# A change to a kernel

A Trainium2 kernel in raw Bass. Each change is traced through the code before it is run; then its result is given, and at the end why.

## The inputs

From the reference program:

~~~python
kernel_name = 'mk_xattn_ffn_d2_seqx_r8_7acc7f'
~~~

The reference program's inputs, by name, type and shape:

~~~text
x: float32 [8, 256, 128]
ctx_1024: float32 [8, 256, 128]
mask_Bx16xS2_ik1: int32 [8, 16, 256]
L0_xattn_Wq: float32 [128, 128]
L0_xattn_bq: float32 [128]
L0_xattn_Wk: float32 [128, 128]
L0_xattn_bk: float32 [128]
L0_xattn_Wv: float32 [128, 128]
L0_xattn_bv: float32 [128]
L0_ffn_W_router: float32 [128, 8]
L0_ffn_b_router: float32 [8]
L0_ffn_W1: float32 [8, 128, 512]
L0_ffn_b1: float32 [8, 512]
L0_ffn_W2: float32 [8, 512, 128]
L0_ffn_b2: float32 [8, 128]
L1_xattn_w_q: float32 [1024, 128]
L1_xattn_w_k: float32 [1024, 128]
L1_xattn_w_v: float32 [1024, 128]
L1_xattn_w_o: float32 [128, 1024]
L1_ffn_W_gate: float32 [128, 8]
L1_ffn_Wg: float32 [8, 128, 352]
L1_ffn_Wu: float32 [8, 128, 352]
L1_ffn_Wd: float32 [8, 352, 128]
~~~

## The kernel

This version passes the check below. Parts that the changes do not touch are left out, as marked.

~~~python
from contextlib import ExitStack
import numpy as np
import concourse.bass as bass
import concourse.mybir as mybir
from concourse.alu_op_type import AluOpType as ALU
F32, F32R, BF16 = mybir.dt.float32, mybir.dt.float32r, mybir.dt.bfloat16
I32, U32 = mybir.dt.int32, mybir.dt.uint32
ACT = mybir.ActivationFunctionType
AX = mybir.AxisListType.X
P = 128
B, S, D, H = 8, 256, 128, 16
QT = S // P
T = B * S
TT = T // P
# ... lines 15 to 19 left out
E, TOPK = 8, 2
# ... lines 21 to 77 left out
def program(nc, a, out):
    xs = [nc.dram_tensor(f"dispatch{n}", (ROWS, PAY), F32, kind="Internal").ap() for n in range(2)]
    yc = [nc.dram_tensor(f"results{n}", (TOPK * T, D), F32, kind="Internal").ap() for n in range(2)]
    with ExitStack() as ctx:
        def sb(name, shape, dt=F32):
            return ctx.enter_context(nc.sbuf_tensor(name, shape, dt))
        ps = ctx.enter_context(nc.psum_tensor("ps", [P, 8, 512], F32))
# ... lines 85 to 89 left out
        wr = sb("wr", [P, 2, E])
# ... lines 91 to 97 left out
        ct = sb("ct", [P, 2, S])
        work = sb("work", [P, 17408])
        pay = sb("pay", [P, 2, QT, TOPK, PAY])
        xnt = sb("xnt", [P, S])
# ... lines 102 to 111 left out
        top = sb("top", [P, TT, 8])
        topi = sb("topi", [P, QT, 8], U32)
        hot = sb("hot", [P, QT, TOPK, E], BF16)
        hots = sb("hots", [P, QT, E], BF16)
        seen = sb("seen", [P, 2, E], BF16)
# ... lines 117 to 120 left out
        hp = sb("hp", [P, QT, TOPK, E])
        sloti = sb("sloti", [P, 2, QT, TOPK], U32)
# ... lines 123 to 128 left out
        before = sb("before", [1, NTILE])
# ... lines 130 to 143 left out
        def cstb(name):
            return cb[:, slice(*_b[name])]
# ... lines 146 to 164 left out
        pt0 = work[:, 2048:6144].rearrange("p (h n) -> p h n", h=8)
        ot0 = work[:, 6144:8192].rearrange("p (r g n) -> p r g n", r=2, g=G)
        w1p = ra[:, :].rearrange("p (w l n) -> p w l n", w=3, l=2)
        qt1 = work[:, 0:4096].rearrange("p (r m n) -> p r m n", r=2, m=M1)
        kt1 = work[:, 4096:8192].rearrange("p (r m n) -> p r m n", r=2, m=M1)
        v1 = work[:, 8192:12288].rearrange("p (r t n) -> p r t n", r=2, t=QT)
        p1 = work[:, 12288:13824].rearrange("p (r h n) -> p r h n", r=2, h=2)
        pt1 = work[:, 13824:15360].rearrange("p (r h n) -> p r h n", r=2, h=2)
        ot1 = work[:, 15360:17408].rearrange("p (m n) -> p m n", m=M1)
        xt = work[:, 0:4 * PAY].rearrange("p (r n) -> p r n", r=4)
        he = work[:, 1024:2048].rearrange("p (r n) -> p r n", r=2)
        ht = work[:, 2048:3072].rearrange("p (r n) -> p r n", r=2)
        hb = work[:, 3072:4096].rearrange("p (r n) -> p r n", r=2)
        ye = work[:, 4096:4096 + 4 * D].rearrange("p (r n) -> p r n", r=4)
        sg = work[:, 5120:5120 + 2 * F1].rearrange("p (r n) -> p r n", r=2)
        yfin = work[:, 8192:12288].rearrange("p (c t d) -> p c t d", c=TOPK, t=TT)
        once = """consts_in bias_in xa_in xb_in wv_in wr_in wo_in b1_in b2_in mask_in
            st_in0 st_in1 wqk_in wqk_hi he_pad wqk_split wup_split st_split w2_in wd_in
            cb_ready mask_clear mask_ones mask_ready half_set v0_clear v0_ready bias_chain bias_ready blank_set blank_ready slots_blank0 slots_blank1
            qk_chi v_evac a_psum a_max mt_psum qm_ready b_psum b_exp ot_psum o_rec o_mul mx_clear seen_set
            s_psum s_max s_nb s_exp s_rec s_norm pt_psum pt_evac v1_evac op_psum wl_hi wl_split up_in0 up_in1 up_hi up_lo fin_in0 fin_in1 fin_in2 fin_in3 fin_one fin_sum out_done
            passed_sp passed_ve passed_po ln0_stats rs0_ready ve_chain rs0_var""".split()
        twice = dict(ctx_in0=64, ctx_in1=64, ctx_hi=B, ctx_split=B, ln_stats0=0, ln_stats1=4 * B, rs_chain0=0, rs_chain1=B, rs_ready0=0, rs_ready1=B, xn_ready=B, xt_psum=B, x_hi=B, x_split=B,
                     qk_psum=4 * B, qk_ready=4 * B, v_psum=B, pv_psum=4 * B, pv_evac=2 * B, x_add=B,
                     pay_ready=B, pay_dest=2 * B, pay_copy=B, t2_psum=B, t2_evac=B, lg_psum=B, top_done=2 * B, idx_done=2 * B,
                     hot_done=B, hots_done=B, seen_done=2 * (B - 1), diff_done=1, exp_done=1, wts_den=1, wts_one=1, wts_done=1, pfx_psum=B,
                     hp_done=B, slot_ready=B, sent0=256, sent1=256, table=17, table_ready=1, ends_ready=1,
# ... lines 192 to 196 left out
        def after(l, name, count):
            return s[name], count + l * twice[name]
# ... lines 199 to 201 left out
        def no(b):
            return 2 * b[0] + b[1]
        def par(b):
            return b[1] % 2
        def half(b):
            return b[0] + b[1] // 2
        def off(b, d):
            return (b[0], b[1] + d)
# ... lines 210 to 213 left out
        def pipeline(prologue, body, epilogue):
            prologue()
            for k in range(B):
                body((0, k), k < B - 1, k > 0)
            epilogue((0, B - 1))
        def pieces(b):
            q0 = {0: 0, 5: 4, 6: 8, 7: 12}.get(no(b)) if isinstance(b[0], int) else None
            return [] if q0 is None else list(range(q0, q0 + 4))
        def piece_parts(q):
# ... lines 223 to 228 stand in the diff
        def batches(body):
            for k in range(-1, B + 1):
                body((0, k))
# ... lines 232 to 236 left out
        def _(sp):
            sp.dma_start(x_sb[:, 0:4, :], a["x"][0:4 * P, :].rearrange("(t p) d -> p t d", p=P)).then_inc(s["xa_in"], 16)
            sp.dma_start(cf[:, :], a["cf"]).then_inc(s["consts_in"], 16)
            sp.dma_start(brow, a["brow"].to_broadcast([3, NB])).then_inc(s["bias_in"], 16)
            sp.dma_start(ct[:, 0, :], a["ctxT"][:, 0:S]).then_inc(s["ctx_in0"], 16)
            sp.dma_start(cbi[:, :], a["cb"]).then_inc(s["cb_ready"], 16)
            sp.dma_start(wv0[:, :], a["wv0"]).then_inc(s["wv_in"], 16)
            sp.dma_start(ct[:, 1, :], a["ctxT"][:, S:2 * S]).then_inc(s["ctx_in1"], 16)
            sp.dma_start(x_sb[:, 4:TT, :], a["x"][4 * P:T, :].rearrange("(t p) d -> p t d", p=P)).then_inc(s["xb_in"], 16)
            sp.dma_start(wr[:, 0, :], a["wr0"]).then_inc(s["wr_in"], 16)
            sp.dma_start(wr[:, 1, :], a["wr1"]).then_inc(s["wr_in"], 16)
            sp.dma_start(b1t[:, :, :], a["b1t"]).then_inc(s["b1_in"], 16)
            sp.dma_start(b2_bc[:, :], a["b2"].to_broadcast([P, E * D])).then_inc(s["b2_in"], 16)
            sp.dma_start(wo1[:, :, :], a["wo1"]).then_inc(s["wo_in"], 16)
            sp.wait_ge(s["blank_ready"], 1)
            for l in range(2):
                sp.dma_start(xs[l][ROWS - P:ROWS, :], blank[:, :]).then_inc(s[f"slots_blank{l}"], 16)
            sp.dma_start(w_dn[:, :], a["w2"]).then_inc(s["w2_in"], 16)
            def context(l, c):
                sp.wait_ge(*after(l, "v_psum", (no(c) - 1) * (4 if l else 1)))
                sp.wait_ge(*after(l, "ctx_split", no(c) - 1))
                sp.dma_start(ct[:, par(c), :], a["ctxT"][:, no(c) * S:(no(c) + 1) * S]).then_inc(s[f"ctx_in{par(c)}"], 16)
            for k in range(2, B):
                context(0, (0, k))
            def tiles(l):
                sp.wait_ge(*after(l, "ends_ready", 1))
                for e in range(E):
                    row = sp.value_load(ends_i[0:1, l, e:e + 1], min_val=e * REGION, max_val=e * REGION + T)
                    sp.dma_start(xs[l][bass.ds(row, P), :], blank[:, :]).then_inc(s[f"slots_blank{l}"], 16)
                sp.wait_ge(s[f"slots_blank{l}"], 16 * (1 + E))
                sp.wait_ge(*after(l, "table_ready", 1))
                sp.wait_ge(*after(l, "sent0", 16 * QT * TOPK * B // 2))
                sp.wait_ge(*after(l, "sent1", 16 * QT * TOPK * B // 2))
                for t in range(NTILE):
                    k = t % 4
                    if t >= 4:
                        sp.wait_ge(*after(l, "e_x", t - 3))
                        sp.wait_ge(*after(l, "e_dst", t - 3))
                    row = sp.value_load(tile_row[0:1, l, t:t + 1], min_val=0, max_val=ROWS - P)
                    sp.dma_start(xt[:, k, :], xs[l][bass.ds(row, P), :]).then_inc(s[f"xe_in{k}"], 16)
            def results(l, c):
                for ch in range(TOPK):
                    src = yc[l][ch * T + no(c) * S:ch * T + (no(c) + 1) * S, :].rearrange("(t p) d -> p t d", p=P)
                    sp.dma_start(ybuf[:, par(c), ch, :, :], src).then_inc(s[f"y_in{par(c)}"], 16)
# ... lines 281 to 291 stand in the diff
                results(0, (0, k))
                context(1, (0, k))
            tiles(1)
            all_out(1)
            for q in range(4):
                for ch in range(TOPK):
                    src = yc[1][ch * T + q * T // 4:ch * T + (q + 1) * T // 4, :].rearrange("(t p) d -> p t d", p=P)
                    sp.dma_start(yfin[:, ch, q * TT // 4:(q + 1) * TT // 4, :], src).then_inc(s[f"fin_in{q}"], 16)
        @block.tensor
        def _(pe):
            m = ps[:, 7, :]
            def transpose_x(l, c, free):
                if free:
                    pe.wait_ge(*free)
                pe.wait_ge(*after(l, "xn_ready", no(c) + 1))
                for t in range(QT):
                    tr = pe.transpose(m[:, t * P:(t + 1) * P], xn[:, par(c), t, :], ident)
                tr.then_inc(s["xt_psum"], 1)
            def project0(c, u):
                w, gp = 1 - u % 2, u // 2
                if u == 0:
                    pe.wait_ge(*after(0, "x_split", no(c) + 1))
                    pe.wait_ge(*after(0, "ctx_split", no(c) + 1))
# ... lines 315 to 322 left out
                for gi in range(2):
# ... lines 324 to 327 left out
                    mm = pe.matmul(o, sel[:, g * P:(g + 1) * P], maskb[:, no(c), :], start=False, stop=True)
                mm.then_inc(s["qk_psum"], 1)
            def values0(c):
                pe.wait_ge(*after(0, "qk_ready", 4 * no(c) + 3))
                for t in range(QT):
                    o = ps[:, 4, t * P:(t + 1) * P]
                    pe.matmul(o, ct[:, par(c), t * P:(t + 1) * P], wv0[:, :], start=True, stop=False)
                    mm = pe.matmul(o, cstb("ones"), cstb("bv"), start=False, stop=True)
                mm.then_inc(s["v_psum"], 1)
# ... lines 337 to 366 left out
            def mix0(b, g):
# ... lines 368 to 374 left out
                for t in range(QT):
                    for j in range(HB):
                        h = HB * g + j
                        mm = pe.matmul(ps[32 * j:32 * j + 32, 6, (g % 2) * S:(g % 2 + 1) * S], v0[:, par(b), t, h, :],
                                       pt0[:, h % 8, t * S:(t + 1) * S], start=(t == 0), stop=(t == QT - 1),
                                       skip_group_check=True)
                mm.then_inc(s["pv_psum"], 1)
# ... lines 382 to 387 left out
            def transpose_t2(l, b, free):
                if free:
                    pe.wait_ge(*free)
                pe.wait_ge(*after(l, "pay_ready", no(b) + 1))
                for t in range(QT):
                    tr = pe.transpose(m[:, t * P:(t + 1) * P], pay[:, par(b), t, 0, 0:D], ident)
                tr.then_inc(s["t2_psum"], 1)
            def logits(l, b, free):
                if free:
# ... lines 397 to 406 stand in the diff
                    pe.wait_ge(*free)
                pe.wait_ge(*after(l, "hots_done", no(b) + 1))
                if l == 0 and no(b) == 0:
                    pe.wait_ge(s["seen_set"], 1)
# ... lines 411 to 422 stand in the diff
                mm.then_inc(s["pfx_psum"], 1)
            pe.wait_ge(s["consts_in"], 16)
            def body0(b):
                c, c2, d = off(b, 1), off(b, 2), off(b, -1)
                for n in range(H):
                    scores0(b, c, n)
                    if n == 0 and ahead(b, 0):
                        need(pe, *after(0, "hp_done", no(b) - 1))
# ... lines 431 to 435 left out
                    if n == 2 and ahead(b, -1):
                        if ahead(b, 0):
                            pe.wait_ge(s["qm_ready"], 2 * no(b) + 2)
                        else:
                            pe.wait_ge(*after(0, "hp_done", no(d)))
# ... lines 441 to 448 left out
                    if n == 9 and ahead(b, 1):
                        if ahead(b, 2):
                            pe.wait_ge(*after(0, "x_split", no(c2) + 1))
# ... lines 452 to 475 left out
            def experts(l):
# ... lines 477 to 479 left out
                pe.wait_ge(*after(l, "hp_done", B))
# ... lines 481 to 484 left out
                for t in range(NTILE + 3):
# ... lines 486 to 494 left out
                    if 0 <= u < NTILE:
# ... lines 496 to 498 left out
                        for half_ in range(2 if l else 1):
                            bank = 1 + 2 * (u % 2) + half_ if l else 1 + u % 2
                            for n, (i, j) in enumerate(((0, 0), (1, 0), (0, 1))):
                                w = w_up[:, bass.ds(e[u] * (ff * (4 if l else 2)) + (2 * half_ + j) * ff, ff)]
                                mm = pe.matmul(ps[:, bank, 0:ff], ex[:, u % 2, i, :], w, start=(n == 0), stop=(n == 2))
                        mm.then_inc(s["e_h"], 1)
# ... lines 505 to 516 left out
                    if u >= 0:
# ... lines 518 to 522 left out
                        for k in range(cc):
                            mm = pe.matmul(ps[:, 7, 0:D], ht[:, u % 2, k * P:(k + 1) * P],
                                           w_dn[:, bass.ds(e[u] * (cc * D) + k * D, D)], start=(k == 0), stop=(k == cc - 1))
# ... lines 526 to 536 stand in the diff
                                       hl[:, par(c), w, j, :], start=(n == 0), stop=(n == 2))
                mm.then_inc(s["qk_psum"], 1)
            def project1_after(c, u, free):
                if free:
                    pe.wait_ge(*free)
# ... lines 542 to 548 stand in the diff
                mm.then_inc(s["v_psum"], 1)
            def scores1(b, pp, first):
                if pp == 0:
                    pe.wait_ge(*after(1, "qk_ready", 8 * no(b) + 8))
                if not (first and pp < 2):
                    pe.wait_ge(s["s_exp"], 8 * no(b) + pp - 1)
                banks = [ps[:, 2 * (pp % 2) + e, :] for e in range(2)]
                head = [slice(64 * e, 64 * e + 64) for e in range(2)]
                for e in range(2):
                    pe.matmul(banks[e][:, 0:3 * P].rearrange("p (c n) -> p c n", c=3)[:, 0:3:2, :], cstb("ident"),
                              cstb("causal").rearrange("p (c n) -> p c n", c=2), start=True, stop=True,
                              skip_group_check=True)
# ... lines 561 to 567 left out
            def turn1(b, pp, first):
                n = 8 * no(b) + pp
                pe.wait_ge(s["s_norm"], n + 1)
                if not (first and pp == 0):
                    pe.wait_ge(s["pt_evac"], n)
                for e in range(2):
                    for k in range(3):
                        tr = pe.transpose(ps[:, 4 + e, k * P:(k + 1) * P], p1[:, pp % 2, e, k * P:(k + 1) * P], ident)
                tr.then_inc(s["pt_psum"], 1)
            def mix1(b, pp, first):
# ... lines 578 to 587 left out
                for e in range(2):
                    mm = pe.matmul(ps[64 * e:64 * e + 64, 6, c0 + P:c0 + S],
                                   v1[:, par(b), 1, (2 * pp + e) * DK1:(2 * pp + e + 1) * DK1],
                                   pt1[:, pp % 2, e, S:3 * P], start=False, stop=True, skip_group_check=True)
                mm.then_inc(s["pv_psum"], 1)
            def output1(b, free):
                pe.wait_ge(*free)
                pe.wait_ge(*after(1, "pv_evac", 4 * no(b) + 4))
                for t in range(QT):
                    for k in range(M1):
                        mm = pe.matmul(m[:, t * P:(t + 1) * P], ot1[:, k, t * P:(t + 1) * P], wo1[:, k, :],
                                       start=(k == 0), stop=(k == M1 - 1))
                mm.then_inc(s["op_psum"], 1)
# ... lines 601 to 603 left out
            def qk(c, u):
                return after(1, "qk_ready", 8 * no(c) + u)
            def vv(c, n):
# ... lines 607 to 617 stand in the diff
                c, d, d2 = off(b, 1), off(b, -1), off(b, -2)
# ... lines 619 to 652 stand in the diff
                            project1_after(c, 7, qk(c, 7))
# ... lines 654 to 674 stand in the diff
        def _(act):
            act.dma_start(stage[:, 0, :], a["wqk"]).then_inc(s["wqk_in"], 16)
            act.dma_start(maskraw, a["mask"]).then_inc(s["mask_in"], 16)
            m = ps[:, 7, :]
            def x_high(l, c):
                act.wait_ge(*after(l, "xt_psum", no(c) + 1))
                act.activation(hl[:, par(c), 0, 0, :], m[:, 0:S], ACT.Copy).then_inc(s["x_hi"], 1)
# ... lines 682 to 687 left out
            def values_out0(c):
                act.wait_ge(*after(0, "v_psum", no(c) + 1))
# ... lines 690 to 702 left out
            def t2_out(l, b):
                act.wait_ge(*after(l, "t2_psum", no(b) + 1))
                act.activation(xnt[:, :], m[:, 0:S], ACT.Copy).then_inc(s["t2_evac"], 1)
# ... lines 706 to 773 left out
            for w in range(3):
                act.wait_ge(s[f"st_in{w % 2}"], 16 * (E // 2 + 1 + w // 2))
                act.activation(w1p[:, w, 0, :], stage[:, w % 2, :], ACT.Copy).then_inc(s["wl_hi"], 1)
# ... lines 777 to 783 stand in the diff
                act.wait_ge(*after(1, "v_psum", 4 * no(c) + n + 1))
                act.activation(v1[:, par(c), t, hf * 512:(hf + 1) * 512], ps[:, bank, :], ACT.Copy).then_inc(s["v1_evac"], 1)
            def load_piece(q):
# ... lines 787 to 791 left out
            def exps1(b, pp, first):
                n = 8 * no(b) + pp
                act.wait_ge(s["s_nb"], n + 1)
                if not (first and pp < 2):
                    act.wait_ge(s["pt_psum"], n - 1)
                    act.wait_ge(s["s_rec"], n - 1)
                for e in range(2):
                    bk = ps[:, 2 * (pp % 2) + e, :]
                    for t, cols in ((0, slice(0, P)), (1, slice(P, 3 * P))):
                        ac = act.activation(p1[:, pp % 2, e, cols], bk[:, cols], ACT.Exp, scale=SC1,
                                            bias=nb1[:, pp % 2, e, t:t + 1], accum_out=rs1[:, pp % 2, e, t:t + 1])
                ac.then_inc(s["s_exp"], 1)
            def take_out1(b, k, first=False):
                act.wait_ge(*after(1, "pv_psum", 8 * no(b) + 2 * k + 2))
                if k == 0 and not first:
                    act.wait_ge(s["op_psum"], no(b))
                act.activation(ot1[:, 2 * k:2 * k + 2, :], ps[:, 6, :].rearrange("p (k n) -> p k n", k=2),
# ... lines 809 to 841 stand in the diff
                        act.wait_ge(s[f"up_in{q % 2}"], 16 * (q // 2 + 1))
                        st, hi, _ = piece_parts(q)
                        act.activation(hi, st, ACT.Copy).then_inc(s["up_hi"], 1)
            def epilogue1(b):
                take_out1(b, 2)
                take_out1(b, 3)
                t2_out(1, b)
# ... lines 849 to 851 left out
            for q in range(4):
                act.wait_ge(s["fin_sum"], q + 1)
                dst = out[q * T // 4:(q + 1) * T // 4, :].rearrange("(t p) d -> p t d", p=P)
                act.dma_start(dst, x_sb[:, q * TT // 4:(q + 1) * TT // 4, :]).then_inc(s["out_done"], 16)
            act.wait_ge(s["out_done"], 64)
        @block.vector
        def _(ve):
# ... lines 859 to 890 left out
            def norm_out(l, b):
                if no(b) >= 2:
                    ve.wait_ge(*after(l, f"sent{par(b)}", 16 * QT * TOPK * half(b)))
                normalise(l, b, 1, lambda t: pay[:, par(b), t, 0, 0:D], "pay_ready", after(l, "rs_ready1", no(b) + 1))
            def x_low(l, c):
                ve.wait_ge(*after(l, "x_hi", no(c) + 1))
                ve.tensor_tensor(hl[:, par(c), 0, 1, :], m[:, 0:S], hl[:, par(c), 0, 0, :], ALU.subtract).then_inc(s["x_split"], 1)
            def qk0(c, u):
                w, gp = 1 - u % 2, u // 2
                ve.wait_ge(s["qk_chi"], 4 * no(c) + u + 1)
                dst = (kb if w else qb)[:, par(c), 2 * gp:2 * gp + 2, :].rearrange("p g n -> p (g n)")
                ve.tensor_tensor(dst, ps[:, BANK0[u], :], chib[:, :, :].rearrange("p g n -> p (g n)"),
                                 ALU.subtract).then_inc(s["qk_ready"], 1)
            def row_max(c, n):
# ... lines 905 to 908 left out
                ve.tensor_reduce(mx0[:, g // 2, :, 32 * j + 26 + g], ps[:, n % 2, :].rearrange("p (t n) -> p t n", t=QT), AX, ALU.max).then_inc(s["a_max"], 1)
            def place_max(c, gp):
                ve.wait_ge(s["mt_psum"], 2 * no(c) + gp + 1)
                q = qb[:, par(c), 2 * gp:2 * gp + 2, :]
                ve.scalar_tensor_tensor(out=q, in0=m[:, None, 0:S].broadcast_to([P, 2, S]), scalar=-1.0, in1=q,
                                        op0=ALU.mult, op1=ALU.add).then_inc(s["qm_ready"], 1)
            def attend0(b, parts=(0, 1, 2)):
# ... lines 916 to 920 left out
                if 1 in parts:
                    ve.wait_ge(s["o_rec"], n)
                    ve.tensor_tensor(att0[:, :, :, :], o[:, :, :, 0:DK0], rec0[:, :, :, None].broadcast_to([P, QT, H, DK0]),
                                     ALU.mult).then_inc(s["o_mul"], 1)
                if 2 in parts:
                    ve.wait_ge(s["o_mul"], n)
                    x2 = x_sb[:, QT * no(b):QT * no(b) + QT, :].rearrange("p t d -> p (t d)")
                    ve.tensor_tensor(x2, x2, att0[:, :, :, :].rearrange("p t h n -> p (t h n)"), ALU.add).then_inc(s["x_add"], 1)
            def choose(l, b, parts=range(4)):
                n = no(b)
# ... lines 931 to 941 stand in the diff
                                     cst("choice")[:, None, :].broadcast_to([P, QT * TOPK, E]),
                                     topi[:, :, 0:TOPK, None].broadcast_to([P, QT, TOPK, E]),
                                     ALU.is_equal).then_inc(s["hot_done"], 1)
                if 3 in parts:
                    ve.wait_ge(*after(l, "hot_done", n + 1))
                    need(ve, *after(l, "seen_done", 2 * n))
                    ve.tensor_tensor(hots[:, :, :], hot[:, :, 0, :], hot[:, :, 1, :], ALU.add).then_inc(s["hots_done"], 1)
            def weight_gap(l):
                ve.wait_ge(*after(l, "top_done", 2 * B))
                ve.tensor_tensor(dlt[:, :], top[:, :, 1], top[:, :, 0], ALU.subtract).then_inc(s["diff_done"], 1)
            def weigh(l):
                w = wts[:, l, :, :]
                ve.wait_ge(*after(l, "exp_done", 1))
                ve.tensor_scalar(den[:, :], edl[:, :], 1.0, None, ALU.add).then_inc(s["wts_den"], 1)
                ve.wait_ge(*after(l, "wts_den", 1))
                ve.reciprocal(w[:, :, 0], den[:, :]).then_inc(s["wts_one"], 1)
# ... lines 958 to 972 stand in the diff
                    nonlocal k
                    k += 1
# ... lines 975 to 981 stand in the diff
                                      cst("lots")[one, None, :].broadcast_to([1, E, T // P]), ALU.is_gt))
                link(ve.tensor_reduce(ntl[:, :], lots[:, :, :], AX, ALU.add))
                link(ve.tensor_tensor_scan(ends[:, :], cst("one8")[one, :], ntl[:, :], 0.0, ALU.mult, ALU.add))
                link(ve.tensor_tensor(past[:, :, :], cst("tile")[one, :, None].broadcast_to([1, NTILE, E]),
                                      ends[:, None, :].broadcast_to([1, NTILE, E]), ALU.is_ge))
                link(ve.tensor_reduce(which[:, :], past[:, :, :], AX, ALU.add))
                link(ve.tensor_tensor(pastn[:, :, :], past[:, :, :], ntl[:, None, :].broadcast_to([1, NTILE, E]), ALU.mult))
                link(ve.tensor_reduce(before[:, :], pastn[:, :, :], AX, ALU.add))
# ... lines 990 to 1004 left out
            def split_bias(cols):
# ... lines 1006 to 1009 left out
                ve.scalar_tensor_tensor(out=o, in0=h, scalar=cst("part2")[split3, :], in1=x, op0=ALU.mult,
                                        op1=ALU.add).then_inc(s["bias_ready"], 1)
            def body0(b):
                c, c2, d = off(b, 1), off(b, 2), off(b, -1)
                has, has2, behind = ahead(b, 1), ahead(b, 2), ahead(b, -1)
                for n in range(H):
# ... lines 1016 to 1023 left out
                    if behind:
# ... lines 1025 to 1027 left out
                        if n == 4:
                            attend0(d, (2,))
                            ve.wait_ge(*after(0, "x_add", no(d) + 1))
# ... lines 1031 to 1081 left out
            def experts(l):
# ... lines 1083 to 1088 left out
                for t in range(NTILE + 3):
# ... lines 1090 to 1117 left out
                    if u >= 0:
# ... lines 1119 to 1124 left out
                        else:
                            ve.tensor_copy(ye[:, u % 4, :], ps[:, 7, 0:D]).then_inc(s["e_yev"], 1)
# ... lines 1127 to 1145 left out
            def row_max1(b, pp, first):
# ... lines 1147 to 1149 left out
                ve.tensor_reduce(mx1[:, r, :, :], ps[:, 2 * r:2 * r + 2, 0:3 * P].rearrange("p h (c n) -> p h c n", c=3),
                                 AX, ALU.max).then_inc(s["s_max"], 1)
# ... lines 1152 to 1154 left out
                if not (first and pp < 2):
                    ve.wait_ge(s["s_exp"], n - 1)
                ve.tensor_scalar(nb1[:, r, :, :], mx1[:, r, :, 0:2], -SC1, None, ALU.mult).then_inc(s["s_nb"], 1)
            def recip1(b, pp, first):
                n = 8 * no(b) + pp
                r = pp % 2
                ve.wait_ge(s["s_exp"], n + 1)
# ... lines 1162 to 1170 left out
            def attend1(b):
                ve.wait_ge(s["op_psum"], no(b) + 1)
                for t in range(QT):
                    ve.tensor_tensor(tokens(b, t), tokens(b, t), m[:, t * P:(t + 1) * P], ALU.add).then_inc(s["x_add"], 1)
                ve.wait_ge(*after(1, "x_add", 2 * no(b) + 2))
            def body1(b, ahead, behind, more=True):
                first = no(b) == 0
# ... lines 1178 to 1193 stand in the diff
                        recip1(d, 7, False)
                    if p == 4 and behind:
                        stats(1, d, 1)
                    if p >= 2:
                        pt_out(b, p - 2, first)
                    elif behind:
# ... lines 1200 to 1214 stand in the diff
                attend1(b)
                stats(1, b, 1)
                norm_out(1, b)
                choose(1, b)
                place(1, b)
# ... lines 1220 to 1231 left out
            for q in range(4):
                ve.wait_ge(s[f"fin_in{q}"], 16 * TOPK)
# ... lines 1234 to 1242 left out
        def _(po):
# ... lines 1244 to 1249 left out
            po.memset(work[:, 13312:14336], 0.0).then_inc(s["mask_clear"], 1)
            po.sem_inc(s["blank_ready"], 1)
            def context_split(l, c):
                po.wait_ge(*after(l, f"ctx_in{par(c)}", 16 * (half(c) + 1)))
                po.tensor_copy(hl[:, par(c), 1, 0, :], ct[:, par(c), :]).then_inc(s["ctx_hi"], 1)
                po.wait_ge(*after(l, "ctx_hi", no(c) + 1))
                po.tensor_tensor(hl[:, par(c), 1, 1, :], ct[:, par(c), :], hl[:, par(c), 1, 0, :], ALU.subtract).then_inc(s["ctx_split"], 1)
            def inverse_root(l, c, z):
                at = slice(QT * no(c), QT * no(c) + QT)
                v, y, ch = var[:, z, at], rstd[:, z, at], f"rs_chain{z}"
                po.wait_ge(*after(l, f"ln_stats{z}", 4 * no(c) + 4))
                po.tensor_scalar(v, mv[:, z, at, 1], EPS, None, ALU.add).then_inc(s[ch], 1)
                po.wait_ge(*after(l, ch, no(c) + 1))
                po.tensor_tensor(y, v, minus_half[:, 0:QT], ALU.pow).then_inc(s[f"rs_ready{z}"], 1)
# ... lines 1264 to 1327 left out
            def send_one(l, b, t, ch):
                if t == 0 and ch == 0:
                    po.wait_ge(*after(l, "pay_dest", 2 * no(b) + 2))
                    po.wait_ge(*after(l, "pay_copy", no(b) + 1))
                    po.wait_ge(*after(l, "slot_ready", no(b) + 1))
# ... lines 1333 to 1368 left out
            def experts(l):
                for t in range(NTILE + 3):
                    u = t - 3
                    if u >= 0:
# ... lines 1373 to 1375 left out
                        po.indirect_dma_start(yc[l], bass.IndirectOffsetOnAxis(ap=dsti[:, k:k + 1], axis=0), ye[:, k, :], None,
                                              bounds_check=TOPK * T - 1, oob_is_err=False).then_inc(s[f"es_out{k}"], 16)
                    if t < NTILE:
                        k = t % 4
                        po.wait_ge(*after(l, f"xe_in{k}", 16 * (t // 4 + 1)))
# ... lines 1381 to 1388 stand in the diff
                po.wait_ge(s["s_rec"], n + 1)
                po.tensor_tensor(p1[:, r, :, 0:P], p1[:, r, :, 0:P], rc1[:, r, :, 0:1].broadcast_to([P, 2, P]), ALU.mult)
                po.tensor_tensor(p1[:, r, :, P:3 * P], p1[:, r, :, P:3 * P], rc1[:, r, :, 1:2].broadcast_to([P, 2, 2 * P]),
                                 ALU.mult).then_inc(s["s_norm"], 1)
# ... lines 1393 to 1398 stand in the diff
                            count_seen(1, d2)
                        if pp in (1, 2, 3, 4):
# ... lines 1401 to 1415 stand in the diff
            po.wait_ge(s["seen_set"], 2)
            po.wait_ge(s["slots_blank1"], 16)
            for k in range(B):
                body1((0, k), k < B - 2, k > 0)
            count_seen(1, (0, 6))
            send(1, (0, 6))
            inverse_root(1, (0, 7), 1)
# ... lines 1423 to 1475 left out
~~~

## The check

Each version is built for the chip and then run in the instruction-level simulator with its race detector on. The run must end, and the outputs must be finite and agree with the reference within bounds. A version can fail by a data race, a semaphore race, a deadlock, NaN or inf, wrong values, a read of memory that it has not written, or a refusal by the build. The simulator fills memory that was never written with NaN and refuses most reads of bytes that still belong to an earlier tile. The race detector takes semaphore waits and drains, with what follows from them, as order. Queue order serves between TensorE's matmuls and transposes, except in the row-tile case below; on another engine it does not order a compute instruction's write after an earlier compute instruction's read, whatever the distance. It also counts as data races, when nothing orders them, two engines on one PSUM bank and 32-partition quadrant, reads included; two matmuls from different row tiles of one tiling mode into one bank and quadrant; and two Pool instructions in which different Q7 cores both read or both write the same 16 partitions, the cores being counted from each operand's start partition. A wait on an engine's compute instruction covers its earlier compute instructions. Most reads of SBUF or PSUM bytes last written under another tensor's name are refused, padding included.

## Change 1, to the kernel above

~~~diff
--- before.py
+++ after.py
@@ -223,6 +223,10 @@
             return stage[:, q % 2, 0:F1], w_up[:, 2 * q * F1:(2 * q + 1) * F1], w_up[:, (2 * q + 1) * F1:(2 * q + 2) * F1]
         def ahead(b, d):
             return not isinstance(b[0], int) or 0 <= no(b) + d < B
+        def lg_at(l):
+            return ps[:, 2, 3 * P:3 * P + QT * E] if l else ps[:, 7, 0:QT * E]
+        def pfx_at(l):
+            return ps[:, 0, 3 * P:3 * P + (QT + 1) * E] if l else ps[:, 7, S:S + (QT + 1) * E]
         def need(eng, sem, count):
             if count > 0:
                 eng.wait_ge(sem, count)
@@ -281,11 +285,14 @@
             def all_out(l):
                 for k in range(4):
                     sp.wait_ge(*after(l, f"es_out{k}", 16 * len(range(k, NTILE, 4))))
+            sp.wait_ge(s["v_psum"], B)
+            sp.wait_ge(s["ctx_split"], B)
+            for k in range(2):
+                sp.dma_start(ct[:, k, :], a["ctxT"][:, k * S:(k + 1) * S]).then_inc(s[f"ctx_in{k}"], 16)
             tiles(0)
             all_out(0)
             for k in range(2):
                 results(0, (0, k))
-                sp.dma_start(ct[:, k, :], a["ctxT"][:, k * S:(k + 1) * S]).then_inc(s[f"ctx_in{k}"], 16)
             sp.dma_start(w_dn[:, 0:E * C1 * D], a["wd"]).then_inc(s["wd_in"], 16)
             for k in range(2, B):
                 sp.wait_ge(*after(0, "comb", k - 1))
@@ -397,10 +404,10 @@
                     pe.wait_ge(*free)
                 pe.wait_ge(*after(l, "t2_evac", no(b) + 1))
                 for t in range(QT):
-                    o = m[:, t * E:(t + 1) * E]
-                    mm = pe.matmul(o, xnt[:, t * P:(t + 1) * P], wr[:, l, :], start=True, stop=bool(l))
+                    o = lg_at(l)[:, t * E:(t + 1) * E]
+                    mm = pe.matmul(o, xnt[:, t * P:(t + 1) * P], wr[:, l, :], start=True, stop=bool(l), skip_group_check=True)
                     if l == 0:
-                        mm = pe.matmul(o, cstb("ones"), cstb("br"), start=False, stop=True)
+                        mm = pe.matmul(o, cstb("ones"), cstb("br"), start=False, stop=True, skip_group_check=True)
                 mm.then_inc(s["lg_psum"], 1)
             def prefix(l, b, free):
                 if free:
@@ -411,12 +418,13 @@
                 pe.wait_ge(*after(l, "seen_done", 2 * no(b)))
                 tri, ones = cstb("tri"), cstb("ones")
                 last = no(b) == B - 1
-                pe.matmul(m[:, S:S + QT * E], ones, seen[:, par(b), None, :].broadcast_to([P, QT, E]), start=True, stop=False,
+                at = pfx_at(l)
+                pe.matmul(at[:, 0:QT * E], ones, seen[:, par(b), None, :].broadcast_to([P, QT, E]), start=True, stop=False,
                           skip_group_check=True)
-                pe.matmul(m[:, S:S + QT * E], tri, hots[:, :, :], start=False, stop=True, skip_group_check=True)
-                mm = pe.matmul(m[:, S + E:S + QT * E], ones, hots[:, 0, :], start=False, stop=True, skip_group_check=True)
+                pe.matmul(at[:, 0:QT * E], tri, hots[:, :, :], start=False, stop=True, skip_group_check=True)
+                mm = pe.matmul(at[:, E:QT * E], ones, hots[:, 0, :], start=False, stop=True, skip_group_check=True)
                 if last:
-                    o = m[:, S + QT * E:S + (QT + 1) * E]
+                    o = at[:, QT * E:(QT + 1) * E]
                     pe.matmul(o, ones, seen[:, par(b), :], start=False, stop=False, skip_group_check=True)
                     for t in range(QT):
                         mm = pe.matmul(o, ones, hots[:, t, :], start=False, stop=(t == QT - 1), skip_group_check=True)
@@ -526,11 +534,11 @@
                         mm.then_inc(s["e_y"], 1)
             experts(0)
             def project1(c, u, bank=7):
-                w, mm_ = u // 4, 2 * (u % 4)
+                w, mm_ = 1 - u // 4, 2 * (u % 4)
                 if u == 0:
+                    pe.wait_ge(*after(1, "ctx_split", no(c) + 1))
+                if u == 4:
                     pe.wait_ge(*after(1, "x_split", no(c) + 1))
-                if u == 4:
-                    pe.wait_ge(*after(1, "ctx_split", no(c) + 1))
                 for k in range(2):
                     for n, (i, j) in enumerate(((0, 0), (1, 0), (0, 1))):
                         mm = pe.matmul(ps[:, bank, k * S:(k + 1) * S], w1p[:, w, i, (mm_ + k) * P:(mm_ + k + 1) * P],
@@ -542,7 +550,8 @@
                 project1(c, u)
             def values1(c, n, free, bank=7):
                 t, hf = divmod(n, 2)
-                pe.wait_ge(*free)
+                if free:
+                    pe.wait_ge(*free)
                 for k, (i, j) in enumerate(((0, 0), (1, 0), (0, 1))):
                     mm = pe.matmul(ps[:, bank, :], hl[:, par(c), 1, i, t * P:(t + 1) * P], w1p[:, 2, j, hf * 512:(hf + 1) * 512],
                                    start=(k == 0), stop=(k == 2))
@@ -607,11 +616,15 @@
                 return (s["v1_evac"], 4 * no(c) + n)
             def prologue1():
                 c = (0, 0)
+                for u in range(4):
+                    project1(c, u, u)
+                for n in range(3):
+                    values1(c, n, None, 4 + n)
+                values1(c, 3, qk(c, 1), 0)
                 transpose_x(1, c, None)
-                for u in range(8):
-                    project1(c, u, u)
-                for n in range(4):
-                    values1(c, n, qk(c, 5 + n), 4 + n)
+                for u in range(4, 8):
+                    pe.wait_ge(*(qk(c, u - 2) if u < 7 else vv(c, 1)))
+                    project1(c, u, u - 3)
                 pe.wait_ge(*vv(c, 4))
             def body1(b, ahead, behind):
                 first = no(b) == 0
@@ -619,34 +632,33 @@
                 for p in range(M1):
                     scores1(b, p, first)
                     if p == 0 and no(b) >= 2:
-                        prefix(1, d2, after(1, "idx_done", 2 * no(d2) + 2))
-                    if ahead:
-                        if p == 0:
-                            pe.wait_ge(*vv(c, 0))
-                            transpose_x(1, c, None)
-                        elif p < 4:
-                            project1_after(c, 2 * p - 1, qk(c, 2 * p - 1))
-                        elif p == 4:
-                            project1_after(c, 6, after(1, "x_add", 2 * no(d) + 2) if behind else qk(c, 6))
-                        elif p == 5:
-                            values1(c, 0, qk(c, 8))
-                        elif p == 6:
-                            values1(c, 2, vv(c, 2))
+                        prefix(1, d2, None)
                     if p == 7 and behind:
-                        transpose_t2(1, d, vv(c, 4) if ahead else None)
-                    if p >= 2:
-                        turn1(b, p - 2, first)
-                    elif behind:
-                        turn1(d, 6 + p, False)
+                        logits(1, d, None)
                     if p >= 3:
                         mix1(b, p - 3, first)
                     elif behind:
                         mix1(d, 5 + p, False)
                     if ahead:
                         if p == 0:
-                            if no(b) >= 2:
-                                pe.wait_ge(*after(1, "hp_done", no(d2) + 1))
-                            project1(c, 0)
+                            transpose_x(1, c, vv(b, 4))
+                        elif p in (1, 2, 3):
+                            project1_after(c, 2 * p - 1, qk(c, 2 * p - 1))
+                        elif p == 4:
+                            project1_after(c, 6, after(1, "x_add", 2 * no(d) + 2) if behind else qk(c, 6))
+                        elif p == 5:
+                            values1(c, 0, qk(c, 8))
+                        elif p == 7:
+                            values1(c, 3, vv(c, 3))
+                    if p == 6 and behind:
+                        transpose_t2(1, d, vv(c, 2) if ahead else None)
+                    if p >= 2:
+                        turn1(b, p - 2, first)
+                    elif behind:
+                        turn1(d, 6 + p, False)
+                    if ahead:
+                        if p == 0:
+                            project1_after(c, 0, after(1, "x_split", no(c) + 1))
                         elif p in (1, 2):
                             project1_after(c, 2 * p, qk(c, 2 * p))
                         elif p == 4:
@@ -654,21 +666,21 @@
                         elif p == 5:
                             values1(c, 1, vv(c, 1))
                         elif p == 6:
-                            values1(c, 3, vv(c, 3))
+                            values1(c, 2, after(1, "t2_evac", no(d) + 1) if behind else vv(c, 2))
                     if p == 3 and behind:
-                        output1(d, qk(c, 6) if ahead else after(1, "hp_done", no(d2) + 1))
-                    if p == 7 and behind:
-                        logits(1, d, None)
+                        output1(d, qk(c, 6) if ahead else vv(b, 4))
             def epilogue1(b):
+                d = off(b, -1)
                 mix1(b, 5, False)
-                prefix(1, off(b, -1), after(1, "idx_done", 2 * no(b)))
+                pe.wait_ge(s["s_exp"], 8 * no(b) + 7)
+                prefix(1, d, None)
                 for pp in (6, 7):
                     turn1(b, pp, False)
                     mix1(b, pp, False)
-                output1(b, after(1, "hp_done", no(b)))
+                output1(b, after(1, "t2_evac", no(d) + 1))
                 transpose_t2(1, b, None)
                 logits(1, b, None)
-                prefix(1, b, after(1, "idx_done", 2 * no(b) + 2))
+                prefix(1, b, after(1, "hp_done", no(b)))
             pipeline(prologue1, body1, epilogue1)
             experts(1)
         @block.scalar
@@ -777,7 +789,7 @@
             experts(0)
             def qk_out(c, u, bank=7):
                 act.wait_ge(*after(1, "qk_psum", 8 * no(c) + u + 1))
-                dst = (kt1 if u // 4 else qt1)[:, par(c), 2 * (u % 4):2 * (u % 4) + 2, :]
+                dst = (qt1 if u // 4 else kt1)[:, par(c), 2 * (u % 4):2 * (u % 4) + 2, :]
                 act.activation(dst, ps[:, bank, :].rearrange("p (k n) -> p k n", k=2), ACT.Copy).then_inc(s["qk_ready"], 1)
             def v_out(c, n, bank=7):
                 t, hf = divmod(n, 2)
@@ -809,33 +821,42 @@
                                ACT.Copy).then_inc(s["pv_evac"], 1)
             def prologue1():
                 c = (0, 0)
-                x_high(1, c)
-                for u in range(8):
+                for u in range(4):
                     qk_out(c, u, u)
                 for n in range(4):
-                    v_out(c, n, 4 + n)
+                    v_out(c, n, 4 + n if n < 3 else 0)
+                x_high(1, c)
+                for u in range(4, 8):
+                    qk_out(c, u, u - 3)
             def body1(b, ahead, behind):
-                first = no(b) == 0 if isinstance(b[0], int) else False
+                first = no(b) == 0
                 c, d = off(b, 1), off(b, -1)
                 for p in range(M1):
-                    if ahead:
-                        if p == 0:
-                            x_high(1, c)
-                        elif p in (1, 2, 3, 4):
-                            qk_out(c, {1: 1, 2: 3, 3: 5, 4: 6}[p])
-                        elif p in (5, 6):
-                            v_out(c, 2 * p - 10)
-                    if p == 7 and behind:
-                        t2_out(1, d)
-                    exps1(b, p, first)
                     if p in (0, 2) and behind:
                         take_out1(d, 2 + p // 2)
                     if p in (4, 6):
                         take_out1(b, p // 2 - 2, first)
-                    if ahead and p in (0, 1, 2, 4):
-                        qk_out(c, {0: 0, 1: 2, 2: 4, 4: 7}[p])
-                    if p in (5, 6) and ahead:
-                        v_out(c, 2 * p - 9)
+                    if ahead:
+                        if p == 0:
+                            x_high(1, c)
+                        elif p in (1, 2, 3):
+                            qk_out(c, 2 * p - 1)
+                        elif p == 4:
+                            qk_out(c, 6)
+                        elif p == 5:
+                            v_out(c, 0)
+                        elif p == 7:
+                            v_out(c, 3)
+                    if p == 6 and behind:
+                        t2_out(1, d)
+                    exps1(b, p, first)
+                    if ahead:
+                        if p in (0, 1, 2):
+                            qk_out(c, 2 * p)
+                        elif p == 4:
+                            qk_out(c, 7)
+                        elif p in (5, 6):
+                            v_out(c, p - 4)
                     for q in pieces(b)[p:p + 1]:
                         if q + 1 < 2 * E:
                             load_piece(q + 1)
@@ -931,11 +952,11 @@
                 if 0 in parts:
                     ve.wait_ge(*after(l, "lg_psum", n + 1))
                     for t in range(QT):
-                        ve.max(top[:, QT * n + t, :], m[:, t * E:(t + 1) * E]).then_inc(s["top_done"], 1)
+                        ve.max(top[:, QT * n + t, :], lg_at(l)[:, t * E:(t + 1) * E]).then_inc(s["top_done"], 1)
                 if 1 in parts:
                     ve.wait_ge(*after(l, "top_done", 2 * n + 2))
                     for t in range(QT):
-                        ve.max_index(topi[:, t, :], top[:, QT * n + t, :], m[:, t * E:(t + 1) * E]).then_inc(s["idx_done"], 1)
+                        ve.max_index(topi[:, t, :], top[:, QT * n + t, :], lg_at(l)[:, t * E:(t + 1) * E]).then_inc(s["idx_done"], 1)
                 if 2 in parts:
                     ve.wait_ge(*after(l, "idx_done", 2 * n + 2))
                     ve.tensor_tensor(hot[:, :, :, :].rearrange("p t c e -> p (t c) e"),
@@ -958,15 +979,17 @@
                 ve.wait_ge(*after(l, "wts_one", 1))
                 ve.tensor_tensor(w[:, :, 1], edl[:, :], w[:, :, 0], ALU.mult).then_inc(s["wts_done"], 1)
                 ve.wait_ge(*after(l, "wts_done", 1))
-            def place(l, b):
+            def place(l, b, parts=(0, 1)):
                 n = no(b)
-                ve.wait_ge(*after(l, "pfx_psum", n + 1))
-                pos = m[:, S:S + QT * E].rearrange("p (t e) -> p t e", t=QT)
-                ve.tensor_tensor(hp[:, :, :, :], hot[:, :, :, :], pos[:, :, None, :].broadcast_to([P, QT, TOPK, E]),
-                                 ALU.mult).then_inc(s["hp_done"], 1)
-                ve.wait_ge(*after(l, "hp_done", n + 1))
-                with nc.allow_low_precision(reason="slots are whole numbers"):
-                    ve.tensor_reduce(sloti[:, par(b), :, :], hp[:, :, :, :], AX, ALU.add).then_inc(s["slot_ready"], 1)
+                if 0 in parts:
+                    ve.wait_ge(*after(l, "pfx_psum", n + 1))
+                    pos = pfx_at(l)[:, 0:QT * E].rearrange("p (t e) -> p t e", t=QT)
+                    ve.tensor_tensor(hp[:, :, :, :], hot[:, :, :, :], pos[:, :, None, :].broadcast_to([P, QT, TOPK, E]),
+                                     ALU.mult).then_inc(s["hp_done"], 1)
+                if 1 in parts:
+                    ve.wait_ge(*after(l, "hp_done", n + 1))
+                    with nc.allow_low_precision(reason="slots are whole numbers"):
+                        ve.tensor_reduce(sloti[:, par(b), :, :], hp[:, :, :, :], AX, ALU.add).then_inc(s["slot_ready"], 1)
             def table(l):
                 k = 0
                 def link(op):
@@ -975,7 +998,7 @@
                     op.then_inc(s["table"], 1)
                     ve.wait_ge(*after(l, "table", k))
                 one = slice(0, 1)
-                total = m[one, S + QT * E:S + (QT + 1) * E]
+                total = pfx_at(l)[one, QT * E:(QT + 1) * E]
                 ve.tensor_copy(ends_i[:, l, :], total).then_inc(s["ends_ready"], 1)
                 link(ve.tensor_tensor(cnt[:, :], total, cst("region")[one, :], ALU.subtract))
                 link(ve.tensor_tensor(lots[:, :, :], cnt[:, :, None].broadcast_to([1, E, T // P]),
@@ -1178,16 +1201,16 @@
                 c, d, d2 = off(b, 1), off(b, -1), off(b, -2)
                 for p in range(M1):
                     if p == 0 and no(b) >= 2:
-                        choose(1, d2)
+                        place(1, d2, (0,))
                     if p == 4 and behind:
                         attend1(d)
-                    if p == 6 and behind:
-                        norm_out(1, d)
+                    if p == 7 and behind:
+                        choose(1, d, (0, 1))
                     row_max1(b, p, first)
+                    if p == 0 and no(b) >= 2:
+                        place(1, d2, (1,))
                     if p == 0 and ahead:
                         x_low(1, c)
-                    if p == 0 and no(b) >= 2:
-                        place(1, d2)
                     if p >= 1:
                         recip1(b, p - 1, first)
                     elif behind:
@@ -1200,15 +1223,18 @@
                         pt_out(d, 6 + p, False)
                     if p == 1 and more:
                         enter1(off(b, 2))
-                    if p == 4 and more:
+                    if p == 5 and behind:
+                        norm_out(1, d)
+                    if p == 6 and more:
                         norm_in(1, off(b, 2))
+                    if p == 7 and behind:
+                        choose(1, d, (2, 3))
                     for q in pieces(b)[p:p + 1]:
                         ve.wait_ge(s["up_hi"], q + 1)
                         st, hi, lo = piece_parts(q)
                         ve.tensor_tensor(lo, st, hi, ALU.subtract).then_inc(s["up_lo"], 1)
             def epilogue1(b):
                 recip1(b, 7, False)
-                choose(1, off(b, -1))
                 place(1, off(b, -1))
                 pt_out(b, 6, False)
                 pt_out(b, 7, False)
@@ -1381,8 +1407,9 @@
                         if t >= 4:
                             po.wait_ge(*after(l, f"es_out{k}", 16 * (t // 4)))
                         po.tensor_copy(dsti[:, k:k + 1], xt[:, k, D:PAY].bitcast(U32)).then_inc(s["e_dst"], 1)
+            context_split(1, (0, 0))
+            context_split(1, (0, 1))
             experts(0)
-            context_split(1, (0, 0))
             def norm1(b, pp):
                 n = 8 * no(b) + pp
                 r = pp % 2
@@ -1393,6 +1420,8 @@
             def body1(b, more, behind):
                 d2 = off(b, -2)
                 for pp in range(M1):
+                    if pp == 4 and behind:
+                        inverse_root(1, off(b, -1), 1)
                     norm1(b, pp)
                     if no(b) >= 2:
                         if pp == 0:
@@ -1401,15 +1430,12 @@
                             send_one(1, d2, (pp - 1) // 2, (pp - 1) % 2)
                     if pp == 2 and more:
                         inverse_root(1, off(b, 2), 0)
-                    if pp == 4 and behind:
-                        inverse_root(1, off(b, -1), 1)
                     if pp == 5 and more:
                         po.wait_ge(*after(1, "v_psum", 4 * no(b) + 4))
                         context_split(1, off(b, 2))
                     if pp == 7 and behind:
                         pack(1, off(b, -1))
             inverse_root(1, (0, 0), 0)
-            context_split(1, (0, 1))
             inverse_root(1, (0, 1), 0)
             po.wait_ge(s["wl_split"], 3)
             po.tensor_scalar(seen[:, 0, :], cst("region"), 1.0 / P, None, ALU.mult).then_inc(s["seen_set"], 1)
~~~

### Trace

1. The diff in order.
 - Helpers: lg_at(1) is bank 2, columns 384:400. pfx_at(1) is bank 0, columns 384:408. Layer 0 stays in bank 7.
 - SP: the first two layer-1 ct loads move ahead of tiles(0), behind v_psum and ctx_split at B.
 - PE logits and prefix: new addresses, skip_group_check.
 - PE project1: w = 1 - u//4, so context units come first; the ctx_split and x_split waits swap.
 - PE values1 accepts no wait. prologue1, body1 and epilogue1 are reordered over banks 0 to 7.
 - ACT: qk_out swaps kt1 and qt1; prologue1 drains context units before x_high; body1 is reordered.
 - VE: choose and place are split in parts and moved; table reads pfx_at; norm_out goes to p 5, norm_in to p 6.
 - Pool: context_split(1, 0) and (1, 1) move ahead of experts(0); inverse_root(…,1) goes before norm1 at pp 4.

2. SP loads. Does the early load overwrite ct still being read? `sp.wait_ge(s["v_psum"], B)` covers PE's reads and `ctx_split` at B covers Pool's. ctx_in0 then goes from 64 to 80, which is what `after(l, "ctx_in0", 16)` asks with twice = 64. This needs nothing from tiles(0), so no cycle arises.

3. Pool's hl write. context_split(1,(0,0)) overwrites hl[:,0,1], and (0,1) overwrites hl[:,1,1], which layer-0 batch 7 used. PE reads the context half in project0 units 0 and 2 (w = 1). values0 waits qk_ready 4c+3 before v_psum, so those units precede it. The ctx_in wait carries that order to Pool. The declaration of hl is left out.

4. Logits and prefix bits. Scores start with start=True in bank 2 or 0 and finish their groups before logits or prefix is issued. The Trainium skill's PSUM page says first_mm clears the bank's bits, not its data, so the scores in columns 0:384 survive. In prefix the first matmul clears bank 0, and the last-batch totals at 400:408 overwrite cleared columns.

5. Could VE or ACT read bank 0 while prefix writes it? At p 0, PE issues scores1(b,0), then prefix(d2). VE issues `place(1, d2, (0,))`, which waits pfx_psum, before row_max1(b,0). ACT's exps1 waits s_nb, which is later on VE. The next bank-0 scores, pp 2, wait s_exp 8n+1. Ordered on both sides.

6. Bank 2 at p 7: scores1(b,7) waits s_exp 8n+6, so exps of pp 5 are done. logits follows, and VE's choose parts 0 and 1 wait lg_psum before row_max1(b,7). The next writer, scores1(b+1,1), waits s_exp 8n+8. In the epilogue, `pe.wait_ge(s["s_exp"], 8 * no(b) + 7)` = 63 covers exps of pp 6 in bank 0. Its final logits follow turn1(7), whose s_norm implies exps of pp 7.

7. Bank 7 in a middle body, b = 3, c = 4, d = 2. transpose_x waits vv(b,4). Unit 0 waits x_split 5, so x_high and x_low are finished. Units 1 to 5 wait for the preceding drain. output1 waits qk(c,6) and unit 6 waits x_add. values 0 waits qk(c,8), values 1 vv(c,1), transpose_t2 vv(c,2), values 2 t2_evac, values 3 vv(c,3). ACT drains in that order: 6, 7, v0, v1, t2, v2, v3. No slot is reused early. For b = 7 with nothing ahead, output1 waits vv(b,4) and transpose_t2 follows x_add through pay_ready.

8. Deadlock around p 4 to 6. VE attend1(d) waits op_psum, issued by PE at p 3. VE recip of 3, then stats, feed Pool's inverse_root at pp 4. VE norm_out at p 5 then gives pay_ready, which PE's transpose_t2 at p 6 needs. ACT t2_out precedes exps of 6, while PE's turn of 4 follows transpose_t2. Each arrow points backward in time. No cycle in the printed lines.

9. Operand swap. Units 0 to 3 use w1p[:,1] with hl half 1 and go to kt1; units 4 to 7 use w = 0 and go to qt1. Values are preserved.

10. Prologue banks. Units 0 to 3 use banks 0 to 3; values use 4, 5, 6, and then 0 after qk(c,1). Unit 4 reuses bank 1 after qk count 2, unit 5 bank 2 after 3, unit 6 bank 3 after 4, unit 7 bank 4 after vv(c,1). ACT's `u - 3` and `4 + n if n < 3 else 0` match.

11. What orders this prologue after experts(0)? Before the change PE began with transpose_x, which waits xn_ready, and both the unit-0 matmul and ACT's first drain came after it. Layer-1 xn needs the combined results. Those come from results(0,…), which SP issues only after `all_out(0)` has waited all es_out counts. That chain stood before every write of qt1, kt1 and v1. It now stands only before x_high.

12. Addresses of the first new write. kt1 is work[:, 4096:8192] with r=2, m=8, n=256. `qk_out(c, 0, 0)` for c = (0,0) writes kt1[:,0,0:2,:], that is columns 4096:4608. `ye = work[:, 4096:4096 + 4 * D]` is columns 4096:4608 too: all four ye slots.

13. Who still uses those columns? VE writes the last tile's result to `ye[:, u % 4, :]` after its e_y matmul. Pool then issues `po.indirect_dma_start(yc[l], …, ye[:, k, :]…)`, which reads the slot until es_out{k} rises. ACT's qk_out waits only qk_psum 1. PE's unit 0 waits only ctx_split B+1, reached before Pool's experts(0). PE queue order puts unit 0 after the last e_y matmul, not after the scatter. An order over the last es_out increments is absent on this path.

14. Could another printed wait supply it? ACT reaches prologue1 from experts(0); its experts body is left out, as are the three PE lines before qk. The printed preparation of w1p by ACT comes before experts(0), so wl_split is no substitute. SP's all_out waits reach ACT only through fin or y_in consumers, which begin on VE after this point. Unless an unprinted line waits es_out, the bytes are unprotected: ACT's write meets the scatter reads. The DMA page says data is known finished only at the full semaphore count.

15. Bank side of the same overlap: the early units avoid bank 7, and transpose_x there waits xn_ready. Expert banks 1 and 2 were consumed before the last ht matmul. Only the SBUF overlap remains.

16. Forecast. Routing banks, the bank-7 chain and the counters close. The fault met first is the early kt1 write over ye at columns 4096:4608, with nothing printed ordering it after the last scatters of experts(0). A race detector would report that whatever the timing. The remaining doubt is the omitted lines around the prologue.

Verdict before the run: it fails with a data race (chance of passing: 22 in 100).

### Result

The version failed with a data race.

~~~text
RaceCondition: Single-core race (core 0)
WRITE(work) without proper synchronization with prior op READ(work) that updates es_out0 to 160, but this WRITE only waited on es_out0 >= 144. The prior op is SDMA packets on SWDGE queue 0 (qPoolDynamic) engines 0,1,2,3,4,5,6,7,8,9,10,11,12,13,14,15 (#79 on engine 0).
Prior Instruction I-17927 :  PL DMACopy out=[dt.float32@results0_set:[[128, 4096], [1, 128]]] in=[dt.float32@work_set+4096:[[17408, 128], [1, 128]], dt.uint32@dsti_set:[[4, 128], [1, 1]], R[Pool_val_4095_17925]] queue=qPoolDynamic mode=Copy oob_is_err=False cce_op=AluOpType.bypass single_packet=False ant_dge_precooked=False  update:S[es_out0]+=16
Current Instruction I-12383 : ACT Activation wait:S[qk_psum]>=33 out=[dt.float32@work_set+4096:[[17408, 128], [1, 512]]] in=[dt.float32@ps_set:[[4096, 128], [1, 512]], 0, 1, 0] func=ActivationFunctionType.Copy  update:S[qk_ready]++1
~~~

## Trying a fix

Steps 12 and 13 found it: the ACT write at `qk_psum` 33 is unit 0 of `prologue1`, into `work` column 4096, while the Pool scatter raising `es_out0` to 160 still reads `ye` there. ACT needs all four final `es_out` counts before its first drain.

~~~diff
--- before.py
+++ after.py
@@ -822,4 +822,6 @@
             def prologue1():
                 c = (0, 0)
+                for k in range(4):
+                    act.wait_ge(*after(0, f"es_out{k}", 16 * len(range(k, NTILE, 4))))
                 for u in range(4):
                     qk_out(c, u, u)
~~~

The waits use the counts of `all_out(0)`, so every scatter read of `ye`, and VE's write before it, precedes the first write of `kt1` and `v1`. The scatters need nothing from `prologue1`, so no cycle arises, and layer 1's increments come after these waits. PE's early matmuls and the context splits stay ahead. The remaining risk is a second fault in the reordered layer-1 body or in left-out lines, which the first stop hid. Chance of passing: 77 in 100.

The patched version passed the check.

The run confirms that full `es_out` counts before ACT's first drain cure the race; the patched version was not run on a chip. Unit 0 covers all four `ye` slots, but the try's "ACT needs all four final `es_out` counts" is not shown. Within one ring a later packet's write comes after an earlier packet's read, so the full count of the last scatter may cover the reads of the earlier ones; no smaller set of waits was run. Given up is the overlap of ACT's first drains, and of values 3 behind them, with the last scatters. That VE's write of `ye` precedes each scatter rests on left-out lines, so it is likely only.

## Why change 1 failed

The message gives the counts and the Trainium skill's DMA page the rule: below its full completion count a DMA is not known to be finished, so an order that reaches only the slot's use before leaves the last scatter's read open. Before the change, `transpose_x(1, c, None)` and `x_high(1, c)` came first and stood, through xn_ready and the left-out lines that add the results, behind SP's `all_out(0)`. Nothing orders these accesses on a chip either, so a scatter could send key values into `results0`.

The trace in hindsight. The forecast was right, with the real cause. Steps 11 to 14 decided it.

Step 11 overstates one point: "It now stands only before x_high". The `qt1` writes still follow it, since `transpose_x` precedes units 4 to 7 and u == 4 waits x_split. The `kt1` and `v1` writes of the prologue lost it.

The message settles step 14's doubt about unprinted lines: the order fell one use of the slot short. Step 14's "only through fin or y_in consumers" is too narrow: the layer-1 `ct` loads from batch 2 on also follow `all_out(0)` on SP, but they reach ACT only after the prologue. VE's last write of `ye` is not named in the message; the patched version likely has it ordered through the scatter that reads the slot. Step 15's claim that banks 1 and 2 "were consumed before the last ht matmul" rested on left-out lines.

To carry over. When a prologue is reordered so that some units no longer follow a long dependency chain, compute the columns of their writes and compare them with every alias of the same buffer that the previous phase's last DMAs or engine instructions may still use. Then look for an order after each such use. For a DMA a wait, direct or through other waits, on its full count serves, and so does the full count of a later DMA that covers the same rings.
